# A change to a kernel

A Trainium2 kernel in raw Bass. Each change is traced through the code before it is run; then its result is given, and at the end why.

## The inputs

From the reference program:

~~~python
kernel_name = 'mk_seq_postln_d2_jaxref_r8_f668f7'
~~~

The reference program's inputs, by name, type and shape:

~~~text
L0_attn_inp: float32 [16, 256, 128]
L0_attn_W_in: float32 [128, 512]
L0_attn_conv_w: float32 [4, 1, 256]
L0_attn_conv_b: float32 [256]
L0_attn_W_x: float32 [256, 32]
L0_attn_W_dt: float32 [256, 256]
L0_attn_b_dt: float32 [256]
L0_attn_W_out: float32 [256, 128]
L0_attn_A: float32 [256, 16]
L0_attn_D: float32 [256]
L0_ffn_w_gate: float32 [352, 128]
L0_ffn_w_up: float32 [352, 128]
L0_ffn_w_down: float32 [128, 352]
L1_attn_Wq: float32 [128, 128]
L1_attn_Wk: float32 [128, 128]
L1_attn_Wv: float32 [128, 128]
L1_attn_Wo: float32 [128, 128]
L1_attn_lambda_q1: float32 [8]
L1_attn_lambda_k1: float32 [8]
L1_attn_lambda_q2: float32 [8]
L1_attn_lambda_k2: float32 [8]
L1_attn_ln_w: float32 [16]
L1_attn_ln_b: float32 [16]
L1_ffn_k0: bool [256, 512]
L1_ffn_k1: bool [512, 512]
L1_ffn_k2: bool [512, 128]
L1_ffn_s0: float32 []
L1_ffn_s1: float32 []
L1_ffn_s2: float32 []
~~~

## The kernel

This version passes the check below. Parts that the changes do not touch are left out, as marked.

~~~python
import math
from contextlib import ExitStack
import concourse.bass as bass
from concourse import mybir
ALU = mybir.AluOpType
ACT = mybir.ActivationFunctionType
AX = mybir.AxisListType
F32 = mybir.dt.float32
BF16 = mybir.dt.bfloat16
I32 = mybir.dt.int32
U8 = mybir.dt.uint8
P = 128
BATCH, SEQ, DM = 16, 256, 128
TILES = BATCH * SEQ // P
GT = 4
GTOK = GT * P
GROUPS = TILES // GT
DI, NS, TAPS = 256, 16, 4
CH = DI // P
LN_EPS = 1e-5
def layout(sizes):
    at, out = 0, {}
    for name, n in sizes:
        out[name] = (at, at + n)
        at += n
    return out, at
MAMBA_COLS, MAMBA_N = layout([
    ("w_in", 2 * DI), ("w_x", CH * 2 * NS), ("w_dt", CH * DI), ("w_out", CH * DM),
    ("conv_r", TAPS * DI), ("conv_b", CH), ("b_dt", CH), ("skip", CH), ("decay", CH * NS),
])
HID = 352
QB = 16
FFN_N = 2 * 3 * DM + HID
ATT_COLS, ATT_N = layout([
    ("wqkv", 3 * DM), ("wo", DM), ("cos", 2 * DM), ("sin", 2 * DM), ("lam", 32), ("lnwc", 1), ("lnbc", 1),
])
HEADS = 8
ATT_RING = 3
STACK, MAX_ROW = 72, 96
KB_N = (2 + 4) * 512 + 4 * DM
LAMBDA_INIT = 0.8 - 0.6 * math.exp(-0.3 * 12)
def wait(eng, sem, value):
    if not (isinstance(value, int) and value <= 0):
        eng.wait_ge(sem, value)
def min_group(a, b):
    return min(a, b) if isinstance(a, int) else a
class Ctx:
    pass
def layer_norm_stats(dve, nc, r, stats, mv, veps, chain, base):
    tiles = r.shape[1]
    for j in range(tiles):
        last = nc.vector.bn_stats(stats[:, j, :], r[:, j, :])
    last.then_inc(chain, 1)
    dve.wait_ge(chain, base + 1)
    nc.vector.tensor_copy(veps[:, 0:1], stats[:, 0, 0:1])
    for j in range(tiles):
        last = nc.vector.bn_aggr(mv[:, j, :], stats[:, j, :])
    last.then_inc(chain, 1)
    dve.wait_ge(chain, base + 2)
def normalize_tiles(nc, out, r, mv, rstd, done):
    for j in range(r.shape[1]):
        last = nc.vector.tensor_scalar(out[:, j, :], r[:, j, :], mv[:, j, 0:1], rstd[:, j:j + 1],
                                       ALU.subtract, ALU.mult)
# ... lines 64 to 73 stand in the diff
        def sb(name, shape, dt=F32):
            return ctx.enter_context(nc.sbuf_tensor("m_" + name, shape, dt))
        def ps(name, shape, dt=F32):
            return ctx.enter_context(nc.psum_tensor("m_" + name, shape, dt))
        def sem(name):
            return ctx.enter_context(nc.semaphore("m_" + name))
        def col(name):
            a, b = MAMBA_COLS[name]
            return k.mprm[:, a:b]
        w_in, w_x, w_dt, w_out = col("w_in"), col("w_x"), col("w_dt"), col("w_out")
        conv_r, conv_b, b_dt, skip, decay = (col(x) for x in ("conv_r", "conv_b", "b_dt", "skip", "decay"))
        ident = k.ident[:]
        center = sb("center", [P, P])
        wk = sb("wk", [P, TAPS, DI])
        wz = sb("wz", [P, DI])
        diag = sb("diag", [P, CH, P])
        xT = sb("xT", [P, 2, SEQ + 3])
        zraw = sb("zraw", [P, CH, GTOK])
        gate = sb("gate", [P, CH, GTOK])
        u = sb("u", [P, 2, CH, GTOK])
        bcs = sb("bcs", [2 * NS, GTOK])
        sp_a = sb("sp_a", [P, CH, GTOK])
        sp_r = sb("sp_r", [P, CH, GTOK])
        delta = sb("delta", [P, 2, CH, GTOK])
        du = sb("du", [P, 2, CH, GTOK])
        Bt = sb("Bt", [P, NS, GTOK])
        Ct = sb("Ct", [P, NS, GTOK])
        dBu = sb("dBu", [P, RD, GTOK])
        hS = sb("hS", [P, RS, GTOK])
        hC = sb("hC", [P, RH, GTOK])
        yg = sb("yg", [P, CH, GTOK])
        r = sb("r", [P, GT, P])
        stats = sb("stats", [P, GT, 6])
# ... lines 107 to 112 stand in the diff
        half_ready = sem("half_ready")
        zeros_ready = sem("zeros_ready")
        center_ready = sem("center_ready")
        diag_ready = sem("diag_ready")
        wcent_done = sem("wcent_done")
        wk_ready = sem("wk_ready")
        wz_ready = sem("wz_ready")
        x_turned = sem("x_turned")
        xT_ready = sem("xT_ready")
        conv_done = sem("conv_done")
        u_ready = sem("u_ready")
        z_done = sem("z_done")
        z_took = sem("z_took")
        gate_ready = sem("gate_ready")
        bc_done = sem("bc_done")
        bc_took = sem("bc_took")
        bc_out = sem("bc_out")
        b_in = [sem(f"b_in{q}") for q in range(NQ)]
        c_in = [sem(f"c_in{q}") for q in range(NQ)]
        dt_done = sem("dt_done")
        sp_step = sem("sp_step")
        delta_ready = sem("delta_ready")
        du_ready = sem("du_ready")
        decay_ready = sem("decay_ready")
        drive_ready = sem("drive_ready")
        scan_ready = sem("scan_ready")
        hcd_ready = sem("hcd_ready")
        hcp_ready = sem("hcp_ready")
        acc_done = sem("acc_done")
        y_step = sem("y_step")
        out_ready = sem("out_ready")
# ... lines 144 to 149 stand in the diff
        def on_dve(n, i):
            return UNITS * n + i - on_pool(n, i)
        def dram_rows(m, row):
            return k.bcd[m % 2, row:row + QS, :].unsqueeze(0).broadcast_to([P, QS, GTOK])
        block = ctx.enter_context(nc.Block())
        @block.sync
        def _(sp):
            for m in range(GROUPS):
                sp.wait_ge(bc_took, m + 1)
                sp.dma_start(k.bcd[m % 2], bcs[:]).then_inc(bc_out, 16)
                sp.wait_ge(bc_out, 16 * (m + 1))
                for q in range(NQ):
                    last = 2 * QS * (q + 1)
                    wait(sp, drive_ready, UNITS * (m - 1) + last)
                    sp.dma_start(Bt[:, QS * q:QS * q + QS, :], dram_rows(m, QS * q)).then_inc(b_in[q], 16)
                    if m:
                        wait(sp, hcd_ready, on_dve(m - 1, last))
                        wait(sp, hcp_ready, on_pool(m - 1, last))
                    sp.dma_start(Ct[:, QS * q:QS * q + QS, :], dram_rows(m, NS + QS * q)).then_inc(c_in[q], 16)
# ... lines 169 to 192 stand in the diff
                nc.vector.tensor_tensor(du[:, m % 2, c], delta[:, m % 2, c], u[:, m % 2, c],
                                        ALU.mult).then_inc(du_ready, 1)
            def leave(m):
                dve.wait_ge(acc_done, UNITS * (m + 1))
                dve.wait_ge(gate_ready, m + 1)
                for c in range(CH):
# ... lines 199 to 204 stand in the diff
                    in1=pp[1][:], op0=ALU.mult, op1=ALU.add).then_inc(r_ready, 1)
            def stat(m):
# ... lines 207 to 216 stand in the diff
                nc.vector.memset(a[:], 0.0).then_inc(zeros_ready, 1)
            dve.wait_ge(k.mprm_loaded, 16)
            dve.wait_ge(wz_ready, 1)
            for t in range(TAPS):
                nc.vector.tensor_tensor(wk[:, t], pp[1][:, 0:DI], conv_r[:, DI * t:DI * t + DI],
                                        ALU.mult).then_inc(wk_ready, 1)
            for c in range(CH):
                nc.vector.tensor_scalar(diag[:, c], ident, skip[:, c:c + 1], None, ALU.mult).then_inc(diag_ready, 1)
            for c in range(CH):
                drive_factor(0, c)
            dve.wait_ge(k.x_loaded, 16)
            for n in range(GROUPS + 1):
                for i in range(UNITS):
                    if n < GROUPS:
                        scan(n, i)
                        if i and not POOL_C[i - 1]:
                            times_c(n, i - 1)
                    if i == 1 and n >= 1:
                        leave(n - 1)
                    if i == 21 and n >= 1:
                        residual(n - 1)
                    if i == 23 and n >= 1:
                        stat(n - 1)
# ... lines 240 to 246 stand in the diff
        @block.scalar
        def _(act):
            def took_xT(m):
                act.wait_ge(x_turned, m + 1)
                nc.scalar.activation(xT[:, :, 1:SEQ + 1], pp[0][:].rearrange("p (a b) -> p a b", a=2),
                                     ACT.Copy).then_inc(xT_ready, 1)
            def took_z(m, c):
                act.wait_ge(z_done, CH * m + c + 1)
                nc.scalar.activation(zraw[:, c], pp[c][:], ACT.Copy).then_inc(z_took, 1)
            def silus(m):
                for c in range(CH):
                    act.wait_ge(conv_done, CH * m + c + 1)
                    wait(act, y_step, CH * (m - 1))
                    nc.scalar.activation(u[:, m % 2, c], pp[c][:], ACT.Silu,
                                         bias=conv_b[:, c:c + 1]).then_inc(u_ready, 1)
            def gates(m):
                act.wait_ge(z_took, CH * m + CH)
                wait(act, y_step, CH * m)
                nc.scalar.activation(gate[:].rearrange("p a b -> p (a b)"), zraw[:].rearrange("p a b -> p (a b)"),
                                     ACT.Silu).then_inc(gate_ready, 1)
            def took_bc(m):
                act.wait_ge(bc_done, m + 1)
                wait(act, bc_out, 16 * m)
                nc.scalar.activation(bcs[:], pp[0][0:2 * NS, :], ACT.Copy).then_inc(bc_took, 1)
            def softplus(m, c, step):
                src = pp[1 - c]
                if step == 0:
                    act.wait_ge(dt_done, CH * m + c + 1)
                    wait(act, delta_ready, CH * (m - 1) + c + 1)
                    nc.scalar.activation(sp_r[:, c], src[:], ACT.Relu, bias=b_dt[:, c:c + 1]).then_inc(sp_step, 1)
                elif step == 1:
                    nc.scalar.activation(sp_a[:, c], src[:], ACT.Abs, bias=b_dt[:, c:c + 1]).then_inc(sp_step, 1)
                else:
                    act.wait_ge(sp_step, 7 * m + 3 * c + 2)
                    nc.scalar.activation(sp_a[:, c], sp_a[:, c], ACT.Exp, scale=-1.0).then_inc(sp_step, 1)
            def log(m):
                act.wait_ge(sp_step, 7 * m + 6)
                nc.scalar.activation(sp_a[:].rearrange("p a b -> p (a b)"), sp_a[:].rearrange("p a b -> p (a b)"),
                                     ACT.Ln, bias=1.0).then_inc(sp_step, 1)
            def decays(n, i):
                s, c = divmod(i, CH)
# ... lines 288 to 297 stand in the diff
                if i == 14:
                    took_bc(m)
                if 16 <= i < 22:
                    softplus(m, (i - 16) // 3, (i - 16) % 3)
                if i == 23:
                    log(m)
                if i == 25:
                    took_z(m, 0)
                if i == 28:
                    took_z(m, 1)
                if i == 31 and m + 1 < GROUPS:
                    took_xT(m + 1)
            act.wait_ge(zeros_ready, 1)
            took_xT(0)
# ... lines 312 to 318 stand in the diff
                for i in range(UNITS):
                    decays(n, i)
                    if n + 1 < GROUPS:
# ... lines 322 to 327 stand in the diff
                pool.wait_ge(sp_step, 7 * m + 7)
                nc.gpsimd.tensor_tensor(delta[:, m % 2, c], sp_a[:, c], sp_r[:, c], ALU.add).then_inc(delta_ready, 1)
            def drive(n, i):
                s, c = divmod(i, CH)
                g = UNITS * n + i
                if s == 0:
                    pool.wait_ge(du_ready, CH * n + c + 1)
                if s % QS == 0 and c == 0:
                    pool.wait_ge(b_in[s // QS], 16 * (n + 1))
                wait(pool, scan_ready, g - RD + 1)
                nc.gpsimd.tensor_tensor(dBu[:, g % RD], du[:, n % 2, c], Bt[:, s], ALU.mult).then_inc(drive_ready, 1)
            def times_c(n, i):
                s = i // CH
                g = UNITS * n + i
# ... lines 342 to 348 stand in the diff
                sum_delta(0, c)
            pool.wait_ge(k.x_loaded, 16)
            for n in range(GROUPS + 1):
                for i in range(UNITS):
                    if n < GROUPS:
                        drive(n, i)
                    a, b = (n, i - LAG) if i >= LAG else (n - 1, UNITS + i - LAG)
                    if 0 <= a < GROUPS and POOL_C[b]:
                        times_c(a, b)
                    if i in (26, 27) and n + 1 < GROUPS:
                        sum_delta(n + 1, i - 26)
                    if i == 29 and n >= 1:
                        pool.wait_ge(stat_chain, 3 * (n - 1) + 3)
                        nc.gpsimd.tensor_tensor(rstd[:], veps[:], k.neg_half[:, 0:GT], ALU.pow).then_inc(rstd_ready, 1)
        @block.tensor
        def _(pe):
            def mm(out, lhsT, rhs, start=True, stop=True):
                return nc.tensor.matmul(out, lhsT, rhs, start=start, stop=stop)
            def turn_x(m):
                wait(pe, z_took, CH * (m - 1) + 1)
                for j in range(GT):
                    last = nc.tensor.transpose(pp[0][:, P * j:P * j + P], k.x_all[:, GT * m + j, :], ident)
                last.then_inc(x_turned, 1)
            def conv(m, c):
                pe.wait_ge(xT_ready, m + 1)
                wait(pe, z_took, CH * m)
                for t in range(TAPS):
                    last = mm(pp[c][:], wk[:, t, P * c:P * c + P], xT[:, :, t:t + SEQ], t == 0, t == TAPS - 1)
                last.then_inc(conv_done, 1)
            def z_proj(m, c):
                if c == 0:
                    pe.wait_ge(sp_step, 7 * m + 5)
                else:
                    pe.wait_ge(sp_step, 7 * m + 2)
                    wait(pe, r_ready, m - 1)
                mm(pp[c][:], wz[:, P * c:P * c + P], xT[:, :, 1:SEQ + 1]).then_inc(z_done, 1)
            def bc_proj(m):
                pe.wait_ge(u_ready, CH * m + CH)
                for c in range(CH):
                    last = mm(pp[0][0:2 * NS, :], w_x[:, 2 * NS * c:2 * NS * c + 2 * NS], u[:, m % 2, c],
                              c == 0, c == CH - 1)
                last.then_inc(bc_done, 1)
            def dt_proj(m, mc):
                if mc:
                    pe.wait_ge(bc_took, m + 1)
                for c in range(CH):
                    last = mm(pp[1 - mc][:], w_dt[:, DI * c + P * mc:DI * c + P * mc + P], u[:, m % 2, c],
                              c == 0, c == CH - 1)
                last.then_inc(dt_done, 1)
            def accumulate(n, i):
                s, c = divmod(i, CH)
                g = UNITS * n + i
                if POOL_C[i]:
                    pe.wait_ge(hcp_ready, on_pool(n, i + 1))
                else:
                    pe.wait_ge(hcd_ready, on_dve(n, i + 1))
                if s == 0:
                    wait(pe, y_step, CH * (n - 1) + c + 1)
                if i in (SKIP_AT, SKIP_AT + 1):
                    mm(yac[c][:], diag[:, c], u[:, n % 2, c], False, False)
                mm(yac[c][:], ident, hC[:, g % RH], s == 0, s == NS - 1).then_inc(acc_done, 1)
            def project_out(m):
                pe.wait_ge(y_step, CH * m + CH)
                pe.wait_ge(sp_step, 7 * min(m + 2, GROUPS - 1) + 2)
                for j in range(GT):
                    for c in range(CH):
                        last = mm(pp[1][:, P * j:P * j + P], yg[:, c, P * j:P * j + P],
                                  w_out[:, P * c:P * c + P], c == 0, c == CH - 1)
                last.then_inc(out_ready, 1)
            def step(m, i):
                if i == 0:
                    conv(m, 0)
                if i == 2:
                    conv(m, 1)
                if i == 8:
                    bc_proj(m)
                if i == 10:
                    dt_proj(m, 0)
                if i == 12:
                    dt_proj(m, 1)
# ... lines 429 to 432 left out
                if i == 26 and m + 1 < GROUPS:
# ... lines 434 to 442 left out
            for i in range(UNITS):
# ... lines 444 to 447 left out
            for n in range(GROUPS + 1):
                for i in range(UNITS):
                    if n < GROUPS:
                        accumulate(n, i)
                    if n + 1 < GROUPS:
# ... lines 453 to 455 left out
def ffn_phase(nc, k):
# ... lines 457 to 461 left out
    with ctx:
        def sb(name, shape, dt=F32):
            return ctx.enter_context(nc.sbuf_tensor("f_" + name, shape, dt))
        def ps(name, shape, dt=F32):
            return ctx.enter_context(nc.psum_tensor("f_" + name, shape, dt))
        def sem(name):
            return ctx.enter_context(nc.semaphore("f_" + name))
        class Quant:
            def __init__(self, name, nb):
                self.nb = nb
                self.scale = sb(name + "_scale", [P, nb])
# ... lines 473 to 489 left out
        mv = sb("mv", [P, GT, 2])
        veps = sb("veps", [P, GT])
        rstd = sb("rstd", [P, GT])
# ... lines 493 to 510 left out
        norm_chain = sem("norm_chain")
        def blocks(eng, body, first=-1):
            for n in range(first, 2):
                body(n)
            with eng.Fori(2, GROUPS - 1) as n:
                body(n)
            for n in range(GROUPS - 1, GROUPS + 2):
                body(n)
        def has(n, lag):
            return not isinstance(n, int) or 0 <= n + lag < GROUPS
        def quant_front(dve, q, src, m):
# ... lines 522 to 525 left out
            nc.vector.tensor_reduce(q.scale[:], src, AX.X, ALU.max, apply_absolute_value=True).then_inc(q.front, 1)
            dve.wait_ge(q.front, b + 1)
            nc.vector.tensor_scalar(q.scale[:], q.scale[:], 1.0 / 6.0, 1e-12, ALU.mult, ALU.max).then_inc(q.front, 1)
            dve.wait_ge(q.front, b + 2)
            nc.vector.reciprocal(q.inv[:], q.scale[:]).then_inc(q.front, 1)
            dve.wait_ge(q.front, b + 3)
            nc.vector.tensor_scalar(q.inv[:], q.inv[:], 1.0 - 2.0 ** -22, None, ALU.mult).then_inc(q.front, 1)
            dve.wait_ge(q.front, b + 4)
            nc.vector.tensor_tensor(q.xs[:], src, q.inv[:].unsqueeze(2).broadcast_to([P, q.nb, QB]),
                                    ALU.mult).then_inc(q.front, 1)
# ... lines 536 to 539 left out
            nc.vector.tensor_scalar(q.magic[:], q.magic[:], 1.0, 1.5 * 2.0 ** 22, ALU.max, ALU.mult).then_inc(q.front, 1)
        def quant_middle(pool, q, m):
            pool.wait_ge(q.front, 7 * m + 7)
            nc.gpsimd.tensor_tensor(q.q[:], q.xs[:], q.magic[:], ALU.add).then_inc(q.middle, 1)
            pool.wait_ge(q.middle, 2 * m + 1)
            nc.gpsimd.tensor_tensor(q.q[:], q.q[:], q.magic[:], ALU.subtract).then_inc(q.middle, 1)
        def quant_back(dve, q, m):
            dve.wait_ge(q.middle, 2 * m + 2)
            nc.vector.tensor_tensor(q.out[:], q.q[:], q.scale[:].unsqueeze(2).broadcast_to([P, q.nb, QB]),
                                    ALU.mult).then_inc(q.back, 1)
# ... lines 550 to 568 left out
        def _(dve):
            def x_blocks(m):
                return k.x_all[:, bass.ds(GT * m, GT), :].rearrange("p a (b e) -> p (a b) e", e=QB)
# ... lines 572 to 576 left out
            def hidden(n, j):
                if has(n, 0):
                    dve.wait_ge(silu_ready, GT * n + j + 1)
                    nc.vector.tensor_tensor(hid[:, j], sg[:, j], up[j % 2][:, 0:HID], ALU.mult).then_inc(hid_ready, 1)
            def body(n):
# ... lines 582 to 588 left out
                if has(n, -2):
                    m = n - 2
                    dve.wait_ge(rstd_ready, m + 1)
                    normalize_tiles(nc, k.x_all[:, bass.ds(GT * m, GT), :], r, mv, rstd, norm_chain)
# ... lines 593 to 600 left out
                if has(n, -1):
                    m = n - 1
                    wait(dve, norm_chain, m)
                    dve.wait_ge(down_ready, GT * m + GT)
                    nc.vector.tensor_tensor(r[:], k.x_all[:, bass.ds(GT * m, GT), :], dn[:], ALU.add).then_inc(r_ready, 1)
                    dve.wait_ge(r_ready, m + 1)
                    layer_norm_stats(dve, nc, r, stats, mv, veps, stat_chain, 3 * m)
                    nc.vector.tensor_scalar(veps[:], mv[:, :, 1], LN_EPS, None, ALU.add).then_inc(stat_chain, 1)
            blocks(dve, body, 0)
            dve.wait_ge(norm_chain, GROUPS)
        @block.gpsimd
        def _(pool):
            quant_middle(pool, qx, 0)
            quant_middle(pool, qw, 0)
            def body(n):
# ... lines 616 to 619 left out
                if has(n, -1):
                    pool.wait_ge(stat_chain, 3 * (n - 1) + 3)
                    nc.gpsimd.tensor_tensor(rstd[:], veps[:], k.neg_half[:, 0:GT], ALU.pow).then_inc(rstd_ready, 1)
            blocks(pool, body, 0)
        @block.scalar
        def _(act):
            for n, dst in enumerate((wgT, wuT)):
                act.wait_ge(w_turned, n + 1)
                nc.scalar.activation(dst[:], (gp[0], up[0])[n][:, 0:HID], ACT.Copy).then_inc(w_copied, 1)
            act.wait_ge(w_turned, 3)
            for c, (_, rows) in enumerate(HC):
                last = nc.scalar.activation(wdT[0:rows, c, :], tx[0:rows, P * c:P * c + P], ACT.Copy)
            last.then_inc(w_copied, 1)
            def body(n):
# ... lines 634 to 638 left out
                if has(n, -1):
                    for j in range(GT):
# ... lines 641 to 644 left out
                        nc.scalar.activation(hqT[:, j % 2, 0:full], src[:, 0:full], ACT.Copy)
                        rows = HC[-1][1]
                        nc.scalar.activation(hqT[0:rows, j % 2, full], src[0:rows, full], ACT.Copy).then_inc(h_copied, 1)
                if has(n, 1):
                    act.wait_ge(x_turned, n + 2)
                    wait(act, up_ready, GT * (n + 1))
                    nc.scalar.activation(xqT[:], tx[:], ACT.Copy).then_inc(x_copied, 1)
            blocks(act, body)
        @block.tensor
        def _(pe):
# ... lines 655 to 657 left out
            for n, dst in enumerate((gp[0], up[0])):
                for c, (at, rows) in enumerate(HC):
                    a = (len(HC) * n + c) * DM
                    last = nc.tensor.transpose(dst[:, at:at + rows], wq[0:rows, a:a + DM], ident[0:rows, 0:rows])
                last.then_inc(w_turned, 1)
            for c, (at, rows) in enumerate(HC):
                a = 2 * len(HC) * DM + at
# ... lines 665 to 667 left out
            def body(n):
# ... lines 669 to 676 left out
                if has(n, -1):
# ... lines 678 to 681 left out
                    def turn(j):
                        wait(pe, h_copied, GT * m + j - 1)
                        for at, rows in HC:
                            last = nc.tensor.transpose(th[j % 2][0:rows, at:at + P], hq[:, j, at:at + rows], ident)
# ... lines 686 to 705 left out
def attention_phase(nc, k):
    NH, HD, MAPS, VW = HEADS, 8, 2 * HEADS, 16
    TS = SEQ // P
# ... lines 709 to 716 left out
    with ctx:
        def sb(name, shape, dt=F32):
            return ctx.enter_context(nc.sbuf_tensor("a_" + name, shape, dt))
        def ps(name, shape, dt=F32):
            return ctx.enter_context(nc.psum_tensor("a_" + name, shape, dt))
        def sem(name):
            return ctx.enter_context(nc.semaphore("a_" + name))
# ... lines 724 to 763 left out
        mv = sb("mv", [P, TS, 2])
        veps = sb("veps", [P, TS])
        rstd = sb("rstd", [P, TS])
# ... lines 767 to 809 left out
        norm_chain = sem("norm_chain")
# ... lines 811 to 844 left out
        def _(dve):
# ... lines 846 to 849 left out
            nc.vector.tensor_tensor(lam4[:], lam[:, 0:4:2, :], lam[:, 1:4:2, :], ALU.mult).then_inc(lam_chain, 1)
            dve.wait_ge(lam_chain, 1)
            nc.vector.tensor_reduce(lam2[:], lam4[:], AX.X, ALU.add).then_inc(lam_chain, 1)
            nc.vector.tensor_scalar(wo_w[:], wo, col("lnwc"), 1.0 - LAM0, ALU.mult, ALU.mult).then_inc(const_ready, 1)
            dve.wait_ge(const_ready, 2)
            nc.vector.tensor_scalar(lnb[:], lnb[:], col("lnbc"), None, ALU.mult).then_inc(const_ready, 1)
            dve.wait_ge(lam_chain, 3)
            nc.vector.scalar_tensor_tensor(out=neg_lam[:], in0=lam2[:, 0:1], scalar=-1.0, in1=lam2[:, 1:2],
                                           op0=ALU.mult, op1=ALU.add).then_inc(lam_chain, 1)
            dve.wait_ge(lam_chain, 4)
            nc.vector.tensor_scalar(neg_lam[:], neg_lam[:], -LAM0, None, ALU.add).then_inc(lam_chain, 1)
            dve.wait_ge(lam_chain, 5)
            dve.wait_ge(const_ready, 4)
            def row_max(n, i):
                m = n + 1
                q, pair = divmod(i, MAPS // 2)
# ... lines 866 to 884 left out
            def leave(m, g):
# ... lines 886 to 889 left out
                nc.vector.tensor_tensor(av[:, :, g].rearrange("p q e (j v) -> p q (e j) v", v=VW),
                                        src[:, :, 0:VW].rearrange("p (q a) v -> p q a v", q=TS),
                                        rec[:, g].rearrange("p (q a) -> p q a", q=TS).unsqueeze(3).broadcast_to(
                                            [P, TS, GM, VW]), ALU.mult).then_inc(left, 1)
            def difference(m):
# ... lines 895 to 897 left out
                nc.vector.scalar_tensor_tensor(out=o[:].rearrange("p (a j) v -> p a (j v)", j=GH), in0=pairs[:, :, 1],
                                               scalar=neg_lam[:, 0:1], in1=pairs[:, :, 0],
                                               op0=ALU.mult, op1=ALU.add).then_inc(o_ready, 1)
            def mean_square(m):
                dve.wait_ge(osq_ready, m + 1)
                wait(dve, rms_chain, 2 * m)
                nc.vector.tensor_reduce(ms[:], osq[:], AX.X, ALU.add).then_inc(ms_ready, 1)
            def head_norm(m):
                dve.wait_ge(rms_chain, 2 * m + 2)
                wait(dve, o_turned, m)
                nc.vector.tensor_tensor(on[:].rearrange("p q (h v) -> p (q h) v", v=VW), o[:],
                                        rms[:].unsqueeze(2).broadcast_to([P, TS * NH, VW]), ALU.mult).then_inc(on_ready, 1)
            def residual(m):
                wait(dve, norm_chain, m)
                dve.wait_ge(out_done, m + 1)
                nc.vector.tensor_tensor(r[:], k.x_all[:, bass.ds(TS * m, TS), :],
                                        ma[:, 0:SEQ].rearrange("p (a b) -> p a b", a=TS), ALU.add).then_inc(r_ready, 1)
                dve.wait_ge(r_ready, m + 1)
                layer_norm_stats(dve, nc, r, stats, mv, veps, stat_chain, 3 * m)
                nc.vector.tensor_scalar(veps[:], mv[:, :, 1], LN_EPS, None, ALU.add).then_inc(stat_chain, 1)
            def normalize(m):
                dve.wait_ge(rstd_ready, m + 1)
                normalize_tiles(nc, k.x_all[:, bass.ds(TS * m, TS), :], r, mv, rstd, norm_chain)
            def body(n, slot):
                for i in range(MAPS):
# ... lines 923 to 926 left out
                    if i == 8 and has(n, -3):
                        normalize(n - 3)
# ... lines 929 to 940 left out
            dve.wait_ge(norm_chain, BATCH)
        @block.gpsimd
        def _(pool):
# ... lines 944 to 947 left out
            def copy_x(m):
                nc.gpsimd.tensor_copy(xin[:], k.x_all[:, bass.ds(TS * m, TS), :]).then_inc(x_ready, 1)
            def rotate(m, s):
# ... lines 951 to 953 left out
                for t in range(TS):
                    last = nc.gpsimd.tensor_tensor(rc[:, t].rearrange("p (a c) -> p a c", a=2),
                                                   qk[:, t].rearrange("p (a c) -> p a c", a=2),
                                                   cos[:, t].unsqueeze(1).broadcast_to([P, 2, P]), ALU.mult)
                last.then_inc(rope, 1)
                for h in range(2):
                    for t in range(TS):
# ... lines 961 to 963 left out
                        for z in range(2):
                            last = nc.gpsimd.tensor_tensor(dst[:, 4 * z:4 * z + 4], src[:, 4 * z:4 * z + 4], fac, ALU.mult)
# ... lines 966 to 968 left out
                nc.gpsimd.tensor_tensor(rot[:], rc[:], rs[:], ALU.add).then_inc(rope, 1)
# ... lines 970 to 985 left out
            def body(n, slot):
                if has(n, -3):
                    pool.wait_ge(stat_chain, 3 * (n - 3) + 3)
                    nc.gpsimd.tensor_tensor(rstd[:], veps[:], k.neg_half[:, 0:TS], ALU.pow).then_inc(rstd_ready, 1)
# ... lines 990 to 1000 left out
                if has(n, -1):
                    m = n - 1
                    pool.wait_ge(ms_ready, m + 1)
                    nc.gpsimd.tensor_tensor(ms_eps[:], ms[:], eps[:], ALU.add).then_inc(rms_chain, 1)
# ... lines 1005 to 1009 left out
        def _(act):
            act.wait_ge(lam_chain, 2)
            nc.scalar.activation(lam2[:], lam2[:], ACT.Exp).then_inc(lam_chain, 1)
            def copy_sums(m, g):
                act.wait_ge(pv_done, HG * m + g + 1)
                wait(act, pv_turned, HG * (m - 1) + g + 1)
                nc.scalar.activation(pvT[:, g], pv[g][:].rearrange("p e t -> p (e t)"), ACT.Copy).then_inc(pv_copied, 1)
            def body(n, slot):
                for u in range(MAPS):
                    if has(n, 0):
# ... lines 1020 to 1023 left out
                        nc.scalar.activation(pT[:, u // 2, u % 2], s2[u % 2][:], ACT.Exp, scale=float(HD) ** -0.25).then_inc(exp_ready, 1)
                    if u == 2 and has(n, -1):
                        copy_sums(n - 1, 1)
                    if u == 3 and has(n, 2):
# ... lines 1028 to 1031 left out
                        nc.scalar.activation(qkT[:], mb[:], ACT.Copy).then_inc(split_a, 1)
                        nc.scalar.activation(part[:, 0].rearrange("p a t -> p (a t)"), mb[:], ACT.Copy).then_inc(split_a, 1)
                    if u == 5 and has(n, 2):
                        act.wait_ge(split_p, 2 * (n + 2) + 1)
                        nc.scalar.activation(part[:, 1].rearrange("p a t -> p (a t)"), res[:], ACT.Copy).then_inc(split_a, 1)
                    if u == 5 and has(n, 3):
                        act.wait_ge(x_turned, n + 4)
                        wait(act, qkv_done, 2 * (n + 3))
                        nc.scalar.activation(xT[:], ma[:, 0:SEQ], ACT.Copy).then_inc(xT_ready, 1)
                    if u == 7 and has(n, 3):
                        m = n + 3
                        for t in range(TS):
                            act.wait_ge(qkv_done, 2 * m + t + 1)
                            wait(act, v_ready, m - 2)
                            nc.scalar.activation(qkv[:, slot, t], (mb, ma)[t][:, 0:3 * P], ACT.Copy).then_inc(qkv_ready, 1)
                    if u == 9 and has(n, -2):
                        act.wait_ge(o_turned, n - 1)
                        wait(act, out_done, n - 2)
                        nc.scalar.activation(oT[:], mb[:, 0:SEQ], ACT.Copy).then_inc(oT_ready, 1)
                    if u == 10 and has(n, 0):
                        copy_sums(n, 0)
                    if u == 13 and has(n, 1):
# ... lines 1054 to 1056 left out
                        nc.scalar.activation(nmT[:], ma[:].bitcast(BF16)[0:3 * MAPS, 0:SEQ], ACT.Copy).then_inc(nmT_ready, 1)
                    if u == 14 and has(n, -1):
# ... lines 1059 to 1061 left out
                        nc.scalar.activation(osq[:], o[:], ACT.Square, scale=VW ** -0.5).then_inc(osq_ready, 1)
            blocks(act, body)
        @block.tensor
        def _(pe):
# ... lines 1066 to 1078 left out
            def maxima(n, slot, i):
                m = n + 1
                s = (slot + 1) % RING
                q, pair = divmod(i, MAPS // 2)
# ... lines 1083 to 1097 left out
            def turn_sums(m, g):
                pe.wait_ge(pv_copied, HG * m + g + 1)
                dst = pv[g][:].rearrange("p e t -> p (e t)")
                for q in range(TS):
                    for e in range(2):
                        at = SEQ * q + P * e
                        last = nc.tensor.transpose(dst[:, at:at + P], pvT[:, g, SEQ * e + P * q:SEQ * e + P * q + P], ident)
                last.then_inc(pv_turned, 1)
            def body(n, slot):
                for u in range(MAPS):
# ... lines 1108 to 1118 left out
                    if u == 2 and has(n, 2):
# ... lines 1120 to 1122 left out
                        for a in range(2):
                            for t in range(TS):
                                at = SEQ * a + P * t
                                last = nc.tensor.transpose(mb[:, at:at + P], rot[:, t, P * a:P * a + P], ident)
# ... lines 1127 to 1171 left out
def mlp_phase(nc, k, out):
# ... lines 1173 to 1175 left out
    with ctx:
        def sb(name, shape, dt=F32):
            return ctx.enter_context(nc.sbuf_tensor("b_" + name, shape, dt))
        def ps(name, shape, dt=F32):
            return ctx.enter_context(nc.psum_tensor("b_" + name, shape, dt))
        def sem(name):
            return ctx.enter_context(nc.semaphore("b_" + name))
# ... lines 1183 to 1200 left out
        mv = sb("mv", [P, GT, 2])
        veps = sb("veps", [P, GT])
        rstd = sb("rstd", [P, GT])
# ... lines 1204 to 1216 left out
        norm_chain = sem("norm_chain")
# ... lines 1218 to 1220 left out
        def blocks(eng, body):
            for n in range(-2, 2):
                body(n, n % 2)
            with eng.Fori(0, (GROUPS - 4) // 2) as i:
                body(2 * i + 2, 0)
                body(2 * i + 3, 1)
            for n in range(GROUPS - 2, GROUPS + 2):
                body(n, n % 2)
        def has(n, lag):
            return not isinstance(n, int) or 0 <= n + lag < GROUPS
# ... lines 1231 to 1244 left out
        def _(sp):
            dst = out.rearrange("b (j p) d -> p (b j) d", p=P)
            def body(n, p):
                if has(n, -2):
                    m = n - 2
                    sp.wait_ge(norm_chain, m + 1)
                    sp.dma_start(dst[:, bass.ds(GT * m, GT), :], k.x_all[:, bass.ds(GT * m, GT), :]).then_inc(stored, 16)
            blocks(sp, body)
            sp.wait_ge(stored, 16 * GROUPS)
        @block.vector
        def _(dve):
            dve.wait_ge(k.kbits_loaded, 32)
            nc.vector.tensor_scalar(w01[:, 0:F], kb[:, F:2 * F], 2.0, -1.0, ALU.mult, ALU.add).then_inc(w_ready, 1)
            nc.vector.tensor_scalar(w0b[:], kb[:, 0:F], 2.0, -1.0, ALU.mult, ALU.add).then_inc(w_ready, 1)
            nc.vector.tensor_scalar(scl2[:], scl[:, 0:2], 2.0, None, ALU.mult).then_inc(w_ready, 1)
# ... lines 1260 to 1266 left out
            def body(n, p):
                if has(n, 2):
                    wait(dve, x_turned, n + 2)
                    nc.vector.tensor_scalar(xin[:], k.x_all[:, bass.ds(GT * (n + 2), GT), :], 1.0, None,
                                            ALU.mult).then_inc(x_ready, 1)
                if isinstance(n, int) and n == -2:
                    nc.vector.tensor_scalar(w01[:, F:], kb[:, 2 * F:], 2.0, -1.0, ALU.mult, ALU.add).then_inc(w_ready, 1)
                for i in range(len(TILES_OF_BLOCK)):
# ... lines 1275 to 1278 left out
                    if tile and tile[0] is H2:
                        _, m, _, c, at = tile
                        dve.wait_ge(h2_done, at + 1)
                        wait(dve, H2.rest_ready, at - H2.ring + 1)
                        nc.vector.tensor_scalar(full_tile(H2, c), hp[c][:], scl2[:, 1:2], 0.0, ALU.mult,
                                                ALU.max).then_inc(H2.full_ready, 1)
                    if i == 6 and has(n, -2):
                        m = n - 2
                        dve.wait_ge(rstd_ready, m + 1)
                        normalize_tiles(nc, k.x_all[:, bass.ds(GT * m, GT), :], r, mv, rstd, norm_chain)
                    if i == 0 and has(n, -2):
                        m = n - 2
                        wait(dve, norm_chain, m)
                        dve.wait_ge(out_done, m + 1)
                        nc.vector.scalar_tensor_tensor(
                            out=r[:].rearrange("p a b -> p (a b)"), in0=op[:].rearrange("p a b -> p (a b)"),
                            scalar=scl[:, 2:3], in1=k.x_all[:, bass.ds(GT * m, GT), :].rearrange("p a b -> p (a b)"),
                            op0=ALU.mult, op1=ALU.add).then_inc(r_ready, 1)
                    if i == 3 and has(n, -2):
                        m = n - 2
                        dve.wait_ge(r_ready, m + 1)
                        layer_norm_stats(dve, nc, r, stats, mv, veps, stat_chain, 3 * m)
                        nc.vector.tensor_scalar(veps[:], mv[:, :, 1], LN_EPS, None, ALU.add).then_inc(stat_chain, 1)
            blocks(dve, body)
        @block.gpsimd
        def _(pool):
            def body(n, p):
                for i in range(len(TILES_OF_BLOCK)):
                    if i == 4 and has(n, -2):
                        pool.wait_ge(stat_chain, 3 * (n - 2) + 3)
                        nc.gpsimd.tensor_tensor(rstd[:], veps[:], k.neg_half[:, 0:GT], ALU.pow).then_inc(rstd_ready, 1)
                    tile = late(n, p, i, 0)
                    if tile:
                        s, m, q, c, at = tile
                        pool.wait_ge(s.high_ready, at + 1)
                        wait(pool, s.low_ready, at - s.ring + 1)
# ... lines 1315 to 1318 left out
        def _(act):
            act.wait_ge(w_ready, 3)
            def high(tile):
                s, m, p, c, at = tile
                if s is H1:
                    act.wait_ge(h1_done, at + 1)
                    wait(act, H1.rest_ready, at - H1.ring + 1)
                    nc.scalar.activation(full_tile(H1, c), gp[c % 2][:], ACT.Relu,
                                         scale=scl2[:, 0:1]).then_inc(H1.full_ready, 1)
                    wait(act, h2_done, FC * (m - 1))
                elif s is X:
                    act.wait_ge(x_turned, m + 1)
                    wait(act, X.rest_ready, m)
                    nc.scalar.activation(full_tile(X, c), tp[:], ACT.Copy).then_inc(X.full_ready, 1)
# ... lines 1333 to 1335 left out
                act.wait_ge(s.full_ready, at + 1)
                nc.scalar.activation(part_tile(s, p, c, 0), full_tile(s, c), ACT.Copy).then_inc(s.high_ready, 1)
            def middle(tile):
                s, m, p, c, at = tile
                act.wait_ge(s.rest_ready, at + 1)
                nc.scalar.activation(part_tile(s, p, c, 1), rest_tile(s, c), ACT.Copy).then_inc(s.middle_ready, 1)
# ... lines 1342 to 1405 left out
def build(nc, io, out):
    ctx = ExitStack()
    with ctx:
        k = Ctx()
        def sb(name, shape, dt=F32):
            return ctx.enter_context(nc.sbuf_tensor(name, shape, dt))
        k.x_all = sb("x_all", [P, TILES, DM])
# ... lines 1413 to 1416 left out
        k.bcd = nc.dram_tensor("bcd", [2, 2 * NS, GTOK], F32, kind="Internal").ap()
# ... lines 1418 to 1423 left out
        with nc.Block() as block:
            @block.sync
            def _(sp):
                x = io["x"].rearrange("b (j p) d -> p (b j) d", p=P)
                sp.dma_start(k.x_all[:, 0:GT], x[:, 0:GT]).then_inc(k.x0_loaded, 16)
                sp.dma_start(k.ident[:], io["ident"]).then_inc(k.ident_loaded, 16)
                sp.dma_start(k.mprm[:], io["mprm"]).then_inc(k.mprm_loaded, 16)
                sp.dma_start(k.x_all[:, GT:], x[:, GT:]).then_inc(k.x_loaded, 16)
# ... lines 1432 to 1442 left out
def kernel(**inputs):
# ... lines 1444 to 1458 left out
    mblocks = {
# ... lines 1460 to 1467 left out
        "decay": chunks(i[m + "A"]),
# ... lines 1469 to 1514 left out
~~~

## The check

Each version is built for the chip and then run in the instruction-level simulator with its race detector on. The run must end, and the outputs must be finite and agree with the reference within bounds. A version can fail by a data race, a semaphore race, a deadlock, NaN or inf, wrong values, a read of memory that it has not written, or a refusal by the build. The simulator fills memory that was never written with NaN and refuses most reads of bytes that still belong to an earlier tile.

## Change 1, to the kernel above

~~~diff
--- before.py
+++ after.py
@@ -64,10 +64,10 @@
     last.then_inc(done, 1)
 def mamba_phase(nc, k):
     UNITS = CH * NS
-    RA, RD, RH, RS = 4, 8, 8, 8
+    RA, RD, RH, RS = 4, 8, 8, 4
     LAG = 4
     NQ, QS = 4, NS // 4
-    POOL_C = [c == 1 and s % 3 != 1 for s in range(NS) for c in range(CH)]
+    POOL_C = [c == 1 and s * 9 % 16 < 9 for s in range(NS) for c in range(CH)]
     SKIP_AT = 14
     ctx = ExitStack()
     with ctx:
@@ -107,6 +107,8 @@
         mv = sb("mv", [P, GT, 2])
         veps = sb("veps", [P, GT])
         rstd = sb("rstd", [P, GT])
+        shift = sb("shift", [P, GT])
+        zero = sb("zero", [P, 2, 1])
         dA = [ps(f"dA{i}", [P, 2, SEQ]) for i in range(RA)]
         yac = [ps(f"yac{c}", [P, GTOK]) for c in range(CH)]
         pp = [ps(f"pp{i}", [P, GTOK]) for i in range(2)]
@@ -144,6 +146,7 @@
         r_ready = sem("r_ready")
         stat_chain = sem("stat_chain")
         rstd_ready = sem("rstd_ready")
+        shift_ready = sem("shift_ready")
         norm_chain = sem("norm_chain")
         def on_pool(n, i):
             return n * sum(POOL_C) + sum(POOL_C[:i])
@@ -169,24 +172,25 @@
         @block.vector
         def _(dve):
             def scan(n, i):
-                s, c = divmod(i, CH)
                 g = UNITS * n + i
                 dve.wait_ge(decay_ready, g + 1)
                 dve.wait_ge(drive_ready, g + 1)
-                at = (n, i - RS + 1) if i >= RS else (n - 1, UNITS + i - RS + 1)
-                if at[0] >= 0:
-                    wait(dve, hcp_ready, on_pool(*at))
-                    wait(dve, hcd_ready, on_dve(*at))
-                nc.vector.tensor_tensor_scan(hS[:, g % RS], dA[g % RA][:].rearrange("p a b -> p (a b)"), dBu[:, g % RD],
-                                             0.0, ALU.mult, ALU.add).then_inc(scan_ready, 1)
+                decay = dA[g % RA][:].rearrange("p a b -> p (a b)")
+                if POOL_C[i]:
+                    at = on_pool(n, i)
+                    wait(dve, hcp_ready, at - RS + 1)
+                    out = hS[:, at % RS]
+                else:
+                    out = decay
+                nc.vector.tensor_tensor_scan(out, decay, dBu[:, g % RD], 0.0, ALU.mult, ALU.add).then_inc(scan_ready, 1)
             def times_c(n, i):
-                s, c = divmod(i, CH)
+                s = i // CH
                 g = UNITS * n + i
                 dve.wait_ge(scan_ready, g + 1)
                 if s % QS == 0:
                     dve.wait_ge(c_in[s // QS], 16 * (n + 1))
                 wait(dve, acc_done, g - RH + 1)
-                nc.vector.tensor_tensor(hC[:, g % RH], hS[:, g % RS], Ct[:, s],
+                nc.vector.tensor_tensor(hC[:, g % RH], dA[g % RA][:].rearrange("p a b -> p (a b)"), Ct[:, s],
                                         ALU.mult).then_inc(hcd_ready, 1)
             def drive_factor(m, c):
                 dve.wait_ge(delta_ready, CH * m + c + 1)
@@ -199,6 +203,7 @@
                     nc.vector.tensor_tensor(yg[:, c], yac[c][:], gate[:, c], ALU.mult).then_inc(y_step, 1)
             def residual(m):
                 dve.wait_ge(out_ready, m + 1)
+                wait(dve, norm_chain, m)
                 nc.vector.scalar_tensor_tensor(
                     out=r[:].rearrange("p a b -> p (a b)"),
                     in0=k.x_all[:, GT * m:GT * m + GT, :].rearrange("p a b -> p (a b)"), scalar=2.0,
@@ -207,10 +212,13 @@
                 dve.wait_ge(r_ready, m + 1)
                 layer_norm_stats(dve, nc, r, stats, mv, veps, stat_chain, 3 * m)
                 nc.vector.tensor_scalar(veps[:], mv[:, :, 1], LN_EPS, None, ALU.add).then_inc(stat_chain, 1)
-            def normalize(m):
+            def shifts(m):
                 dve.wait_ge(rstd_ready, m + 1)
-                normalize_tiles(nc, k.x_all[:, GT * m:GT * m + GT, :], r, mv, rstd, norm_chain)
+                wait(dve, norm_chain, m)
+                nc.vector.scalar_tensor_tensor(out=shift[:], in0=mv[:, :, 0], scalar=-1.0, in1=rstd[:],
+                                               op0=ALU.mult, op1=ALU.mult).then_inc(shift_ready, 1)
             nc.vector.memset(xT[:], 0.0).then_inc(zeros_ready, 1)
+            nc.vector.memset(zero[:], 0.0).then_inc(zeros_ready, 1)
             dve.wait_ge(k.ident_loaded, 16)
             nc.vector.tensor_scalar(center[:], ident, -1.0 / DM, None, ALU.add).then_inc(center_ready, 1)
             for a in dA:
@@ -240,7 +248,7 @@
                     if i in (27, 28) and n + 1 < GROUPS:
                         drive_factor(n + 1, i - 27)
                     if i == 30 and n >= 1:
-                        normalize(n - 1)
+                        shifts(n - 1)
                 if n < GROUPS and not POOL_C[UNITS - 1]:
                     times_c(n, UNITS - 1)
             dve.wait_ge(norm_chain, GROUPS)
@@ -288,10 +296,21 @@
                 g = UNITS * n + i
                 if s == 0:
                     act.wait_ge(delta_ready, CH * n + c + 1)
-                wait(act, scan_ready, g - RA + 1)
+                before = (n, i - RA) if i >= RA else (n - 1, UNITS + i - RA)
+                if before[0] >= 0 and not POOL_C[before[1]]:
+                    act.wait_ge(hcd_ready, on_dve(before[0], before[1] + 1))
+                    nc.scalar.activation(dA[g % RA][:, :, 0:1], zero[:], ACT.Copy)
+                else:
+                    wait(act, scan_ready, g - RA + 1)
                 nc.scalar.activation(dA[g % RA][:, :, 1:SEQ],
                                      delta[:, n % 2, c].rearrange("p (a b) -> p a b", a=2)[:, :, 1:SEQ],
                                      ACT.Exp, scale=decay[:, NS * c + s:NS * c + s + 1]).then_inc(decay_ready, 1)
+            def normalize(m):
+                act.wait_ge(shift_ready, m + 1)
+                for j in range(GT):
+                    last = nc.scalar.activation(k.x_all[:, GT * m + j, :], r[:, j, :], ACT.Identity,
+                                                scale=rstd[:, j:j + 1], bias=shift[:, j:j + 1])
+                last.then_inc(norm_chain, 1)
             def step(m, i):
                 if i == 10:
                     silus(m)
@@ -312,7 +331,7 @@
             act.wait_ge(k.mprm_loaded, 16)
             act.wait_ge(wcent_done, 1)
             nc.scalar.activation(wz[:], pp[1][:, DI:2 * DI], ACT.Copy).then_inc(wz_ready, 1)
-            act.wait_ge(zeros_ready, 1 + RA)
+            act.wait_ge(zeros_ready, 2 + RA)
             for i in range(UNITS):
                 step(0, i)
             for n in range(GROUPS):
@@ -322,6 +341,10 @@
                         step(n + 1, i)
                     if i == 10:
                         gates(n)
+                    if i == 4 and n >= 2:
+                        normalize(n - 2)
+            normalize(GROUPS - 2)
+            normalize(GROUPS - 1)
         @block.gpsimd
         def _(pool):
             def sum_delta(m, c):
@@ -342,7 +365,7 @@
                 pool.wait_ge(scan_ready, g + 1)
                 pool.wait_ge(c_in[s // QS], 16 * (n + 1))
                 wait(pool, acc_done, g - RH + 1)
-                nc.gpsimd.tensor_tensor(hC[:, g % RH], hS[:, g % RS], Ct[:, s], ALU.mult).then_inc(hcp_ready, 1)
+                nc.gpsimd.tensor_tensor(hC[:, g % RH], hS[:, s % RS], Ct[:, s], ALU.mult).then_inc(hcp_ready, 1)
             nc.gpsimd.memset(k.neg_half[:], -0.5).then_inc(half_ready, 1)
             pool.wait_ge(half_ready, 1)
             for c in range(CH):
~~~

### Trace

1. The diff, in order.
- Constants: `RS` goes from 8 to 4; `POOL_C` becomes `c == 1 and s * 9 % 16 < 9`.
- New SBUF tensors `shift` [P, GT] and `zero` [P, 2, 1]; new semaphore `shift_ready`.
- DVE `scan`: Pool units write `hS[:, at % RS]`; the others write in place over `dA[g % RA]`, a PSUM tensor.
- DVE `times_c` reads `dA` in place of `hS`.
- `residual` gains a wait on `norm_chain`; DVE `normalize` becomes `shifts`; `zero` gets a memset.
- ACT `decays`: waits on `hcd_ready` or `scan_ready`, and restores column 0.
- ACT gains `normalize`, called at `i == 4` and twice after the loop; `zeros_ready` is awaited at `2 + RA`.
- Pool `times_c` reads `hS[:, s % RS]`.

2. `POOL_C`. For s = 0..15, `s * 9 % 16` is 0, 9, 2, 11, 4, 13, 6, 15, 8, 1, 10, 3, 12, 5, 14, 7. Values below 9 occur at s = 0, 2, 4, 6, 8, 9, 11, 13, 15: nine units per group, at i = 1, 5, 9, 13, 17, 19, 23, 27, 31. `on_pool` and `on_dve` derive from the list, so the counts used by PE and SP follow it. Unit 31 is a Pool unit, so the DVE tail call is skipped, and Pool reaches it at the next group's i = 3. The last n, equal to `GROUPS`, gives that visit for the final group.

3. In-place scan. Does another engine touch the bank between the scan and its consumer? For a DVE unit g, the scan writes `dA[g % 4]`, `times_c` waits `scan_ready >= g + 1`, and ACT may reuse the bank for g + 4 only after `hcd_ready >= on_dve(n, i + 1)`, the count once that unit is multiplied. For g = 0 and ACT unit 4: `on_dve(0, 1)` = 1. For i = 1 of a later group, the predecessor is i = 29 of the group before, c = 1, s = 14, value 14, a DVE unit; `before` gives (n - 1, 29). Closed by the `hcd_ready` wait.

4. Column 0. The decay at column 0 of each sequence half must be zero, so that the scan restarts. The in-place scan overwrites it; ACT copies `zero` into `[:, :, 0:1]` after the wait and before the Exp into `1:SEQ`. The Exp carries `decay_ready`, and the ScalarE queue is strict FIFO. A Pool unit leaves `dA` unchanged, so the else branch needs no copy. The new access to `dA` is a 4-byte PSUM access, legal for ScalarE. `zero` is written on DVE, and ACT waits `zeros_ready >= 6`: one for xT, one for zero, four for dA.

5. The scan has one PSUM input and one SBUF input; DVE `times_c` likewise. The skill page on PSUM allows VectorE one tensor input from PSUM, so both are legal. Pool keeps only SBUF operands.

6. Layer norm. `shifts(m)` reads `mv` and `rstd` after `rstd_ready >= m + 1`. ACT `normalize(m)` reads r, rstd and shift after `shift_ready >= m + 1`. Can r be overwritten early? `residual(m)` waits `norm_chain >= m`. At n = 2, i = 21, residual(1) needs normalize(0), issued by ACT at n = 2, i = 4, whose shift came at DVE n = 1, i = 30. For the last, n = GROUPS needs `norm_chain` GROUPS - 1, met by the first call after the ACT loop. Pool's rstd for m follows stat(m), which follows residual(m). No cycle and no early overwrite.

7. Slots of `hS`, write side: `at = on_pool(n, i)` and `out = hS[:, at % RS]`. In group 0:
- i = 1, s = 0: at 0, slot 0.
- i = 5, s = 2: at 1, slot 1.
- i = 9, s = 4: at 2, slot 2.
- i = 13, s = 6: at 3, slot 3.
- i = 17, s = 8: at 4, slot 0.
- i = 31, s = 15: at 8, slot 0.
Group 1 starts at 9, slot 1.

8. Read side: Pool's `times_c` has `s = i // CH` and reads `hS[:, s % RS]`:
- i = 1: slot 0, equal.
- i = 5: s = 2, slot 2, while its scan wrote slot 1.
- i = 9: s = 4, slot 0, written slot 2.
- i = 13: slot 2, written slot 3.
- i = 31: slot 3, written slot 0.
The indices agree only by accident.

9. Does some order cover the access at i = 5 anyway? Pool runs `drive(0, 9)` and then `times_c(0, 5)`, which waits `scan_ready >= 6`, `c_in[0] >= 16`, and `acc_done` at 5 - 8 + 1 = -2, which is no wait. It reads slot 2. The writer of slot 2 is `scan(0, 9)`: it waits `decay_ready >= 10`, `drive_ready >= 10` and `hcp_ready` at 2 - 4 + 1 = -1, no wait. The drive increment comes from the instruction before the Pool read, not from the read. ACT's decay 9 has predecessor 5, a Pool unit, and waits `scan_ready >= 6`. DVE's earlier `times_c(0, 7)` waits for `acc_done` at 0 or less. Neither direction is ordered: the scan write and the Pool read of `hS[:, 2]` can overlap.

10. What would the read return? If Pool goes first, slot 2 has no earlier write, so it holds the NaN fill. If scan 9 goes first, finite data of the wrong unit is read. The missing order holds on every schedule, whereas the NaN depends on timing. Later trips repeat it: `times_c(0, 9)` reads slot 0, which scan 17 rewrites after `hcp_ready >= 1` alone, satisfied by unit 1.

11. Forecast: the layer-norm move and in-place scan close, but writer and reader of `hS` use different indices. The unordered pair `scan(0, 9)` and Pool `times_c(0, 5)` on slot 2 is present on every schedule, so a data race is ranked first. A read of the unwritten slot is the close rival; wrong values would follow if neither were reported.

Verdict before the run: it fails with a data race (chance of passing: 2 in 100).

### Result

The version read memory that it had not written, or went out of bounds.

~~~text
RuntimeError: Attempt to read data for sbuf tensor m_hS (id: 27) accessed memory that's uninitialized
~~~

## Trying a fix

Step 8 found it: for i = 5, `scan` writes `hS` slot 1 but Pool's `times_c` reads slot 2. Step 10 gives the message's `m_hS`: the read preceded any write to its slot. The reader needs the writer's index, `on_pool(n, i) % RS`, which the `hcp_ready` wait already protects.

~~~diff
--- before.py
+++ after.py
@@ -366,5 +366,5 @@
                 pool.wait_ge(c_in[s // QS], 16 * (n + 1))
                 wait(pool, acc_done, g - RH + 1)
-                nc.gpsimd.tensor_tensor(hC[:, g % RH], hS[:, s % RS], Ct[:, s], ALU.mult).then_inc(hcp_ready, 1)
+                nc.gpsimd.tensor_tensor(hC[:, g % RH], hS[:, on_pool(n, i) % RS], Ct[:, s], ALU.mult).then_inc(hcp_ready, 1)
             nc.gpsimd.memset(k.neg_half[:], -0.5).then_inc(half_ready, 1)
             pool.wait_ge(half_ready, 1)
~~~

`scan_ready >= g + 1` now orders the matching write before the Pool read, and `hcp_ready >= at - RS + 1` orders that read before the slot's next write. No count or allocation changes. The four slots reach back at most 16 units, all multiplied by Pool under `LAG`, so no cycle appears. The remaining risk is a second fault in the in-place scan or the moved `normalize` that the early stop hid; their printed waits close. Chance of passing: 90 in 100.

The patched version passed the check.

The run confirms that one index on both sides ends the uninitialized read, and no second fault appeared; the patched version was not run on a chip. This cures the fault and adds no order: slot count, waits and in-place scan stay, and nothing is given up. No other printed `hS` access needs mending. The run did not test the in-place scan or the moved `normalize` separately.

## Why change 1 failed

By the code, a ring must be read at the index under which it was written. Before the change `scan` and both `times_c` used `g % RS`, and `scan` waited on `hcp_ready` and `hcd_ready` before reusing a slot. On a chip (not run) unit 5 would be multiplied by stale bytes or unit 9's state, and unit 13 would read slot 2 while its own state lies in slot 3.

The trace in hindsight. Steps 7, 8 and 10 reached the faulty line and even the unwritten slot. The error is the ranking in steps 10 and 11: "The missing order holds on every schedule, whereas the NaN depends on timing." The missing order is real, but it does not say that the race is reported before the uninitialized read. The printed order argues for the read: `drive(n, i)` at i = 9 directly precedes `times_c(0, 5)` on Pool, and `scan(0, 9)` waits on that same drive, so the write could hardly be finished when the read began.

Step 10 has a second false claim, that `scan 17` rewrites slot 0 "after `hcp_ready >= 1` alone". Every scan also has `dve.wait_ge(drive_ready, g + 1)`, here 18. Pool issues drive 17 after `times_c(0, 9)`, and the Trainium skill's TensorE page calls GPSIMD strict FIFO per Q7, so that completion covers the earlier read. The pair is ordered. Step 9's finding for `scan(0, 9)` stands, since its drive precedes the read.

To carry over. When a change gives a ring a new slot index on the writing or the reading side, tabulate written and read slots for the first few units. If a mismatched slot has had no earlier write, compare when its first writer can start with when the reader is issued before ranking a race above an uninitialized read.
